# A change to a kernel

A Trainium2 kernel in raw Bass. Each change is traced through the code before it is run; then its result is given, and at the end why.

## The inputs

From the reference program:

~~~python
kernel_name = 'mk_sandwich_d1_jaxref_r4_3dfba7'
~~~

The reference program's inputs, by name, type and shape:

~~~text
L0_attn_hidden_states: float32 [16, 512, 512]
L0_attn_Wq_down: float32 [384, 512]
L0_attn_Wq_up: float32 [512, 384]
L0_attn_Wkv_down: float32 [128, 512]
L0_attn_k_up: float32 [16, 128, 32]
L0_attn_v_up: float32 [16, 128, 32]
L0_attn_Wo: float32 [512, 512]
L0_ffn_gate_up_packed: int32 [2816, 64]
L0_ffn_gate_up_scales: float16 [4, 2816]
L0_ffn_down_packed: int32 [512, 176]
L0_ffn_down_scales: float16 [11, 512]
~~~

## The kernel

This version passes the check below. Parts that the changes do not touch are left out, as marked.

~~~python
from contextlib import ExitStack
import concourse.bass as bass
import numpy as np
from concourse import mybir
B, L, D = 16, 512, 512
H, HD = 16, 32
RQ, RKV = 384, 128
I = 1408
P = 128
NT = L // P
KC = D // P
HG = P // HD
NG = H // HG
MI = I // P
GROUPS = D // P
UNITS = 2 * MI + MI
S_X, S_W, S_WQ, S_W4 = 2.0 ** 4, 2.0 ** 8, 2.0 ** 6, 2.0 ** 6
S_C, S_QK, S_V, S_H = 2.0 ** 4, 2.0 ** 4, 2.0 ** 6, 2.0 ** -8
S_SCORE = S_QK * S_QK
ROW_MAX = 1024.0
FP8_SCALE = 2.0 ** 6
EPS, RMS_EPS = 1e-5, 1e-6
COUNTS = {
    "dense": (0, 13, 43, 43), "freev": (0, 9, 31, 31), "freea": (0, 4, 12, 12), "spare": (0, 4, 8, 8),
    "sparefree": (0, 4, 8, 8), "hi": (0, 13, 17, 17),
    "mx": (0, 64, 64, 64), "low": (0, 64, 64, 64), "rowsum": (0, 64, 64, 64), "ln": (0, 2, 2, 2), "mh": (0, 2, 2, 2),
# ... lines 27 to 34 left out
ATT_JOBS = {"C": 0, "Q": 1, "K": 3, "Q1": 7, "V": 9}
BOTH_JOBS = {"WO": 0, "C": 4, "Q": 5, "K": 7, "Q1": 11, "V": 13, "F": 17, "D": 17 + 2 * MI}
FFN_JOBS = {"WO": 0, "F": 4, "D": 4 + 2 * MI}
TAKES = {"WO": "a", "C": "v", "Q": "v", "K": "v", "Q1": "v", "V": "a", "F": "v", "D": "a"}
HALF = H * NT // 2
AHEAD = 46
SLOTS = ([((2 * s, 2 * s + 1), ()) for s in range(AHEAD // 2)] +
         [((AHEAD + s,), (s,)) for s in range(H * NT - AHEAD)] +
         [((), (H * NT - AHEAD + 2 * s, H * NT - AHEAD + 2 * s + 1)) for s in range(AHEAD // 2)])
NS = len(SLOTS)
LN_SUMS, LN_SPLIT, LN_ROWS, LN_COPY = (16, 41), (16, 42), (19, 43), (20, 44)
LN2 = 0.6931471805599453
LN1_SLOT = 44
BEHIND = 4
THREE = 18
X_STAGES = 2
STEEP = 2
V_FIRST = 2
FIRST_UNITS = 4
UNIT_SLOT = [-1] * FIRST_UNITS + [2 * k for k in range(UNITS - FIRST_UNITS)]
DOWN_SLOT = 15
RING = 3
ACT_UNITS = [u for u in range(UNITS) if u < FIRST_UNITS or u % 2]
GU_PRODUCTS = 3 * KC
D_PRODUCTS = 3 * MI
D_FIRST = 18
F_FIRST = 24
D_TAIL = 12
PER_SLOT = [8] * (AHEAD // 2) + [5] * (H * NT - AHEAD) + [3.5] * (AHEAD // 2)
LN_AT = (16, 41)
PER_SLOT[17], PER_SLOT[18], PER_SLOT[41] = 11, 10, 11
UP_PRODUCTS = 2 * MI * GU_PRODUCTS
ALL_PRODUCTS = UP_PRODUCTS + NT * D_PRODUCTS
def cut(slot):
    todo = ALL_PRODUCTS - D_TAIL - F_FIRST
    return F_FIRST + int(todo * sum(PER_SLOT[:slot]) / sum(PER_SLOT) + 0.5)
def units_of(slot):
    return [u for u in range(UNITS) if UNIT_SLOT[u] == slot]
def act_units(u):
    return sum(1 for n in ACT_UNITS if n <= u)
def done(products):
    return next((s for s in range(NS) if cut(s + 1) >= products), NS) if products > F_FIRST else -2
def up_done(m, up):
    return done(GU_PRODUCTS * (2 * m + up + 1))
def down_done(i):
    return done(UP_PRODUCTS + (D_PRODUCTS + D_FIRST, 2 * D_PRODUCTS, 3 * D_PRODUCTS, 4 * D_PRODUCTS)[i])
def layer_program(nc, x, wq_down, wq_up_t, wkv_down_t, k_up_t, v_up_t, wo_t, gu_packed, gu_scales,
                  dn_packed, dn_scales, aug_q, aug_k, tri, eye32, eye16, eye_big, out):
    f32, f16, bf16 = mybir.dt.float32, mybir.dt.float16, mybir.dt.bfloat16
    i32, fp8 = mybir.dt.int32, mybir.dt.float8e4
    ACT, ALU = mybir.ActivationFunctionType, mybir.AluOpType
    ctx = ExitStack()
    with ctx:
        def sb(name, shape, dt):
            return ctx.enter_context(nc.sbuf_tensor(name, shape, dt))
        wq = sb("wq", [P, 2, KC, D], f16)
        wkv = sb("wkv", [P, 2, KC, RKV], f16)
        kup = sb("kup", [P, 2, D], f16)
        vup = sb("vup", [P, 2, D], f16)
        wo = sb("wo", [P, 2, KC, D], f16)
        wgu = sb("wgu", [P, 2, KC, 2 * I], f16)
        wdn = sb("wdn", [P, 2, MI, D], f16)
        xin = sb("xin", [P, NT, D], f32)
        GUW, DNW = 2 * MI * (D // 8), KC * (I // 8)
        W, NSC = GUW + DNW, 2 * MI * GROUPS + KC * MI
        late = sb("late", [P, 2 * W + NSC], f32)
        x1 = late[:, 0:NT * D].rearrange("p (a b) -> p a b", a=NT)
        stage = late[:, NT * D:NT * D + 2 * D].rearrange("p (a b) -> p a b", a=2)
        tb = late[:, NT * D + 2 * D:NT * D + 4 * D].rearrange("p (a b) -> p a b", a=2)
        ct = sb("ct", [P, 2, L], f16)
# ... lines 105 to 119 left out
        x2t = arena[:, X20:X20 + KC * L].bitcast(f16).rearrange("p (s a b) -> p s a b", s=2, a=KC)
        codes = late[:, 0:2 * W].bitcast(i32).rearrange("p (e w) -> p e w", e=2)
        codes8 = late[:, 0:2 * W].bitcast(fp8).rearrange("p (e w) -> p e w", e=2)
        sc32 = late[:, 2 * W:2 * W + NSC]
        packed = arena[:, O0:O0 + W].bitcast(i32)
        bits1 = arena[:, O0 + W:O0 + W + GUW].bitcast(i32)
        sc16 = arena[:, O0 + W + GUW:O0 + W + GUW + NSC // 2].bitcast(f16)
        WBLK0 = HT0 + 4 * NG * L // 2
        bits2 = arena[:, WBLK0:WBLK0 + GUW].bitcast(i32)
        AUG = 6
        wblk = arena[:, WBLK0:WBLK0 + RING * D].rearrange("p (r a b) -> p r a b", r=RING, a=4)
        raw = wgu[:, :, :, :].rearrange("p a b c -> p (a b c)").bitcast(f32)
        raw_wqd = raw[:, 0:3 * D].rearrange("p (a b) -> p a b", a=3)
        raw_wqu = raw[:, 3 * D:6 * D].rearrange("p (a b) -> p a b", a=3)
        raw_kup = raw[:, 6 * D:7 * D]
        raw_vup = raw[:, 7 * D:8 * D]
        raw_wkv = raw[:, 8 * D:9 * D].rearrange("p (a b) -> p a b", a=KC)
        raw_wo = raw[:, 9 * D:13 * D].rearrange("p (a b) -> p a b", a=KC)
        mmax = sb("mmax", [P, L], bf16)
        tri_sb = sb("tri_sb", [P, P], f16)
        oc = sb("oc", [P, L], f32)
        id32 = sb("id32", [P, P], f32)
        id16 = sb("id16", [P, P], f16)
        idbig = sb("idbig", [P, P], f16)
        ncol = sb("ncol", [P, H * NT], f32)
        scol = sb("scol", [P, H * NT], f32)
        lcol = sb("lcol", [P, H * NT], f32)
        mh = sb("mh", [P, 2, 3 * HALF], f16)
        mh32 = mh[:, :, 0:2 * HALF].bitcast(f32)
        mrow = sb("mrow", [3 * HALF, 2, P], f16)
        half = sb("half", [P, NT], f32)
        st6 = {n: sb("st6_" + n, [P, NT, 6], f32) for n in ("ln1", "ln2", "ln3", "lo")}
        mv = {n: sb("mv_" + n, [P, NT, 2], f32) for n in ("ln1", "ln2", "ln3", "lo")}
        ve = {n: sb("ve_" + n, [P, NT], f32) for n in ("ln1", "ln2", "ln3", "lo")}
        rs = {n: sb("rs_" + n, [P, NT], f32) for n in ("ln1", "ln2", "ln3", "lo")}
        def ps(name):
            return ctx.enter_context(nc.psum_tensor(name, [P, 512], f32))
        dense = [ps(f"dense{i}") for i in range(3)]
        low_bank = [ps(f"low{i}") for i in range(2)]
        score = [ps(f"score{i}") for i in range(2)]
        psO = ps("psO")
# ... lines 161 to 163 left out
        def prob_of(s):
            return probs[0 if s % 2 == 0 else 1 if s < X_STAGES else 2]
        def st_bank(e):
            return score[e % 2] if e < THREE else (score + low_bank[1:])[e % 3]
        def mx_bank(k):
            return spare[k % 4] if k < AHEAD else low_bank[k % 2]
        sem = {n: ctx.enter_context(nc.semaphore("s_" + n)) for n in COUNTS}
        s_wq = ctx.enter_context(nc.semaphore("s_wq"))
        s_w = ctx.enter_context(nc.semaphore("s_w"))
        s_wo = ctx.enter_context(nc.semaphore("s_wo"))
        s_gu = ctx.enter_context(nc.semaphore("s_gu"))
        s_dn = ctx.enter_context(nc.semaphore("s_dn"))
        s_dn_sc = ctx.enter_context(nc.semaphore("s_dn_sc"))
        s_dbits = ctx.enter_context(nc.semaphore("s_dbits"))
        s_wo_lo = ctx.enter_context(nc.semaphore("s_wo_lo"))
        s_id = ctx.enter_context(nc.semaphore("s_id"))
        s_zero_q = ctx.enter_context(nc.semaphore("s_zero_q"))
        s_zero_k = ctx.enter_context(nc.semaphore("s_zero_k"))
        s_const = ctx.enter_context(nc.semaphore("s_const"))
        s_aug = ctx.enter_context(nc.semaphore("s_aug"))
        s_passed_v = ctx.enter_context(nc.semaphore("s_passed_v"))
        s_passed_t = ctx.enter_context(nc.semaphore("s_passed_t"))
        s_mask = ctx.enter_context(nc.semaphore("s_mask"))
        s_half = ctx.enter_context(nc.semaphore("s_half"))
        s_bits = ctx.enter_context(nc.semaphore("s_bits"))
        s_prep_mm = ctx.enter_context(nc.semaphore("s_prep_mm"))
        s_prep_hi = ctx.enter_context(nc.semaphore("s_prep_hi"))
        s_prep_lo = ctx.enter_context(nc.semaphore("s_prep_lo"))
        s_raw_hi = ctx.enter_context(nc.semaphore("s_raw_hi"))
        s_raw_lo = ctx.enter_context(nc.semaphore("s_raw_lo"))
        s_blk = ctx.enter_context(nc.semaphore("s_blk"))
        s_own_hi = ctx.enter_context(nc.semaphore("s_own_hi"))
        def val(name, t, k):
            pre, n0, nb, n_last = COUNTS[name]
            if isinstance(t, int) and t == 0:
                return pre + k
            if isinstance(t, int) and t == B:
                return pre + n0 + nb * (B - 2) + n_last + k
            return nb * t + (pre + n0 - nb + k)
        def jobs(t):
            if isinstance(t, int) and t == 0:
                return ATT_JOBS
            return FFN_JOBS if isinstance(t, int) and t == B else BOTH_JOBS
        def job_f(t, m, up):
            return jobs(t)["F"] + 2 * m + up
        def job_q(t, g):
            return jobs(t)["Q"] + g if g < 2 else jobs(t)["Q1"] + g - 2
        def taken(eng, t, n):
            j = jobs(t)
            kind_of = lambda n: max((k for k in j if j[k] <= n), key=lambda k: j[k])
            who = TAKES[kind_of(n)] if n >= 0 else "a"
            count = sum(1 for i in range(n + 1) if TAKES[kind_of(i)] == who) if n >= 0 else n + 1
            eng.wait_ge(sem["free" + who], val("free" + who, t, count))
        def bank(t, n):
            j = jobs(t)
            if "F" in j and n >= j["F"]:
                return dense[(n - j["F"] + 1) % 3]
            return wide_dense[(n + (3 if isinstance(t, int) and t == 0 else 0)) % 4]
        def terms(w, a, n):
            out_ = []
            for c in range(n):
                out_ += [(w(0, c), a(0, c)), (w(0, c), a(1, c)), (w(1, c), a(0, c))]
            return out_
        def stack_q(queue, lo_g, hi_g, done):
            for slot, s in enumerate((0, 1, 0)):
                for a in range(HG):
                    queue.dma_start(
                        qst[HD * slot:HD * slot + HD, :, :].rearrange("p (g a) l -> p g a l", a=HG)[:, lo_g:hi_g, a, :],
                        qk[HD * a:HD * a + HD, s, lo_g:hi_g, :]).then_inc(sem[done], 16)
        def stack_k(queue, a):
            for slot, s in enumerate((0, 0, 1)):
                queue.dma_start(
                    kst[HD * slot:HD * slot + HD, :, :].rearrange("p (g a) l -> p g a l", a=HG)[:, :, a, :],
                    qk[HD * a:HD * a + HD, 2 + s, :, :]).then_inc(sem[f"kst{a}"], 16)
        def stacked_k(eng, t):
            for a in range(HG):
                eng.wait_ge(sem[f"kst{a}"], val(f"kst{a}", t, 48))
        def unit_src(u):
            if u < 2 * MI:
                return (codes8[:, :, 256 * u:256 * u + 256].rearrange("p e (g j) -> p e g j", g=4),
                        sc32[:, GROUPS * u:GROUPS * u + GROUPS])
            m = u - 2 * MI
            return (codes8[:, :, 4 * GUW:4 * W].rearrange("p e (g j) -> p e g j", g=4)[:, :, :, 64 * m:64 * m + 64],
                    sc32[:, 2 * MI * GROUPS:NSC].rearrange("p (g m) -> p g m", m=MI)[:, :, m])
        def unit_dst(u, s):
            if u < 2 * MI:
                return wgu[:, s, :, P * u:P * u + P]
            return wdn[:, s, u - 2 * MI, :].rearrange("p (a b) -> p a b", a=4)
        block = ctx.enter_context(nc.Block())
        @block.tensor
        def _(pe):
            def open_job(t, n):
                j = jobs(t)
                if "F" in j and n >= j["F"] + 3:
                    taken(pe, t, n - 3)
                elif "F" in j and n >= j["F"]:
                    taken(pe, t, (j["V"], j["V"] + 1, j["V"] + 3)[n - j["F"]] if "V" in j else (1, 2, 0)[n - j["F"]])
                elif n >= 4:
                    taken(pe, t, n - 4)
                elif not (isinstance(t, int) and t == 0):
                    if n == 3:
                        pe.wait_ge(sem["oh"], val("oh", t, 0))
                    else:
                        taken(pe, t, n - 3)
            def products(dst, tt, first=True, last=True):
                for k, (w, a) in enumerate(tt):
                    ins = nc.tensor.matmul(dst, w, a, start=first and k == 0, stop=last and k == len(tt) - 1)
                return ins
            def transposes(c, src):
                for i in range(NT):
                    ins = nc.tensor.transpose(spare[c][:, P * i:P * i + P], src(i), id32[:, :])
                ins.then_inc(sem["spare"], 1)
            def prepare():
                pe.wait_ge(s_wq, 32)
                for c in range(KC):
                    for r in range(3):
                        ins = nc.tensor.matmul(wide_dense[c][:, :], raw_wqd[:, r, P * c:P * c + P], raw_wqu[:, r, :],
                                               start=r == 0, stop=r == 2)
                    ins.then_inc(s_prep_mm, 1)
                pe.wait_ge(s_id, 16)
            def unit(u):
                pe.wait_ge(s_blk, u + 1)
                if u >= RING:
                    pe.wait_ge(s_prep_lo, KC + u - RING + 1)
                for g in range(4):
                    ins = nc.tensor.transpose(dense[u % RING][:, P * g:P * g + P], wblk[:, u % RING, g, :], id32[:, :])
                ins.then_inc(s_prep_mm, 1)
            def step(t, att, ffn, nxt):
# ... lines 292 to 319 left out
                    def job_products_q(g):
                        n = job_q(t, g)
                        open_job(t, n)
                        products(bank(t, n)[:, :],
                                 terms(lambda s, c: wq[:, s, c, P * g:P * g + P], lambda s, c: xt[:, s, c, :], KC)
                                 ).then_inc(sem["dense"], 1)
# ... lines 326 to 335 left out
                    def job_v(i):
                        open_job(t, j["V"] + i)
                        products(bank(t, j["V"] + i)[:, :],
                                 terms(lambda s, c: ct[:, s, P * i:P * i + P], lambda s, c: vup[:, s, :], 1)
                                 ).then_inc(sem["dense"], 1)
                    for i in range(V_FIRST):
                        job_v(i)
                if ffn:
                    for i in range(NT):
                        pe.wait_ge(sem["ln3"], val("ln3", t, i + 1))
                        for c in range(KC):
                            ins = nc.tensor.transpose(spare[c][:, P * i:P * i + P], xn2[:, i, P * c:P * c + P],
                                                      id32[:, :])
                            if i == NT - 1:
                                ins.then_inc(sem["spare"], 1)
                if att:
                    for i in range(V_FIRST, NT):
                        job_v(i)
                def ffn_up(m, up, a, b):
                    n = job_f(t, m, up)
                    if a == 0:
                        open_job(t, n)
                    col = I * up + P * m
                    tt = terms(lambda s, c: wgu[:, s, c, col:col + P], lambda s, c: x2t[:, s, c, :], KC)
                    for c in range(KC if m == 0 and not up else 0):
                        pe.wait_ge(sem["sparefree"], val("sparefree", t, (4 if att else 0) + c + 1))
                        products(bank(t, n)[:, :], tt[3 * c:3 * c + 2], c == 0, False)
                        ins = products(bank(t, n)[:, :], tt[3 * c + 2:3 * c + 3], False, c == KC - 1)
                    if m or up:
                        ins = products(bank(t, n)[:, :], tt[a:b], a == 0, b == GU_PRODUCTS)
                    if b == GU_PRODUCTS:
                        ins.then_inc(sem["dense"], 1)
                def ffn_down(i, a, b):
                    n = j["D"] + i
                    if a == 0:
                        open_job(t, n)
                    tt = terms(lambda s, m: ht[:, s, m, P * i:P * i + P], lambda s, m: wdn[:, s, m, :], MI)
                    pe.wait_ge(sem["hl"], val("hl", t, (b + 2) // 3))
                    ins = products(bank(t, n)[:, :], tt[a:b], a == 0, b == D_PRODUCTS)
                    if b == D_PRODUCTS:
                        ins.then_inc(sem["dense"], 1)
                def run(a, b):
                    start = 0
# ... lines 379 to 389 left out
                def lse_rows(part):
                    dst = (psO, low_bank[0])[part]
                    pe.wait_ge(sem["mh"], val("mh", t, part + 1))
                    nc.tensor.transpose(dst[0:3 * HALF, 0:P // 2].bitcast(f16), mh[:, part, :],
                                        id16[:, :]).then_inc(sem["mt"], 1)
                def maximum(k):
# ... lines 396 to 404 left out
                    nc.tensor.matmul(mx_bank(k)[:, 0:P * (i + 1)], qst[0:P - 3, h, P * i:P * i + P],
                                     kst[0:P - 3, h, 0:P * (i + 1)], start=True, stop=True).then_inc(sem["mx"], 1)
                def transposed(e):
                    s, a = e // HG, e % HG
                    h, kt = HG * (s // NT) + a, s % NT
                    wide = L - P * kt
                    if e == 0 or e == HALF:
                        pe.wait_ge(sem["mrow"], val("mrow", t, 48 if e == 0 else 96))
                    if e == THREE + 2:
                        pe.wait_ge(sem["rowsum"], val("rowsum", t, H * NT))
                    elif e >= 2:
                        pe.wait_ge(sem["exp"], val("exp", t, e - 1 if e < THREE + 2 else e - 2))
                    ins = nc.tensor.matmul(st_bank(e)[:, 0:wide], kst[:, h, P * kt:P * kt + P],
                                     qst[:, h, P * kt:L], start=True, stop=h >= STEEP)
                    if h < STEEP:
                        ins = nc.tensor.matmul(st_bank(e)[:, 0:P], idbig[:, :], tri_sb[:, :], start=False, stop=True)
                    ins.then_inc(sem["st"], 1)
                def values(s):
                    g, kt = s // NT, s % NT
                    wide = L - P * kt
                    pe.wait_ge(sem["keep"], val("keep", t, s + 1))
                    if kt == 0 and g > 0:
                        pe.wait_ge(sem["oh"], val("oh", t, g))
                    for a in range(HG):
                        ins = nc.tensor.matmul(psO[HD * a:HD * a + HD, P * kt:L],
                                               v[:, kt, HD * (HG * g + a):HD * (HG * g + a) + HD],
                                               prob_of(s)[:, a, 0:wide], start=kt == 0, stop=kt == NT - 1)
                    ins.then_inc(sem["pv"], 1)
                if not att:
                    for m in range(MI):
                        ffn_up(m, 0, 0, 12)
                        ffn_up(m, 1, 0, 12)
                    for i in range(NT):
                        ffn_down(i, 0, D_PRODUCTS)
                    return
                if ffn:
                    run(0, cut(0))
                if isinstance(t, int) and t == 0:
                    pe.wait_ge(s_aug, 80)
                    pe.wait_ge(s_const, 48)
                    pe.wait_ge(sem["freev"], val("freev", t, 9))
# ... lines 446 to 474 left out
        def _(act):
            def prepare():
                act.wait_ge(s_w, 48)
                for dst, src in ((wkv[:, 0, :, :], raw_wkv), (kup[:, 0, :], raw_kup), (vup[:, 0, :], raw_vup)):
                    nc.scalar.activation(dst, src, ACT.Copy, scale=S_W).then_inc(s_raw_hi, 1)
                for c in range(KC):
                    act.wait_ge(s_prep_mm, c + 1)
                    nc.scalar.activation(wq[:, 0, c, :], wide_dense[c][:, :], ACT.Copy, scale=S_WQ).then_inc(s_prep_hi, 1)
            def unit(u):
                if u in ACT_UNITS:
                    act.wait_ge(s_prep_mm, KC + u + 1)
                    nc.scalar.activation(unit_dst(u, 0), dense[u % RING][:, :].rearrange("p (a b) -> p a b", a=4),
                                         ACT.Copy).then_inc(s_prep_hi, 1)
            def step(t, att, ffn, nxt):
                j = jobs(t)
                n_spare = [0]
                def high(n, dst, scale):
                    act.wait_ge(sem["dense"], val("dense", t, n + 1))
                    nc.scalar.activation(dst, bank(t, n)[:, :], ACT.Copy, scale=scale).then_inc(sem["hi"], 1)
                def high_spare(c, dst, scale):
                    n_spare[0] += 1
                    act.wait_ge(sem["spare"], val("spare", t, n_spare[0]))
                    nc.scalar.activation(dst, spare[c][:, :], ACT.Copy, scale=scale).then_inc(sem["hi"], 1)
                def tanh(m):
                    if m >= 2:
                        act.wait_ge(sem["hl"], val("hl", t, m - 1))
                    n = job_f(t, m, 0)
                    act.wait_ge(sem["dense"], val("dense", t, n + 1))
                    nc.scalar.activation(tb[:, m % 2, :], bank(t, n)[:, :], ACT.Tanh,
                                         scale=0.5 / (S_X * S_W4)).then_inc(sem["tanh"], 1)
                def o_copy(g):
                    act.wait_ge(sem["pv"], val("pv", t, NT * g + NT))
                    if g or not (isinstance(t, int) and t == 0):
                        act.wait_ge(sem["ol"], val("ol", t, g))
                    nc.scalar.activation(oc[:, :], psO[:, :], ACT.Copy).then_inc(sem["oh"], 1)
                def row_sum(k):
                    wide = P * (k % NT + 1)
                    act.wait_ge(sem["low"], val("low", t, k + 1))
                    nc.scalar.activation(mx_bank(k)[:, 0:wide], mx_bank(k)[:, 0:wide], ACT.Exp, scale=-1.0,
                                         bias=ncol[:, k:k + 1], accum_out=scol[:, k:k + 1]).then_inc(sem["rowsum"], 1)
                def inverse_guess(part):
                    act.wait_ge(sem["guess"], val("guess", t, part + 1))
                    nc.scalar.activation(mh32[:, part, :], lcol[:, HALF * part:HALF * part + HALF], ACT.Exp,
                                         scale=-1.0).then_inc(sem["ln"], 1)
                def row_copy(part):
                    act.wait_ge(sem["mt"], val("mt", t, part + 1))
                    nc.scalar.activation(mrow[:, part, :], (psO, low_bank[0])[part][0:3 * HALF, 0:P // 2].bitcast(f16), ACT.Copy
                                         ).then_inc(sem["mrowc"], 1)
                def y_copy(i):
                    n = j["D"] + i
                    act.wait_ge(sem["dense"], val("dense", t, n + 1))
                    act.wait_ge(sem[f"out{i % 2}"], val(f"out{i % 2}", t, 16 * (i // 2)))
                    nc.scalar.activation(stage[:, i % 2, :], bank(t, n)[:, :], ACT.Copy).then_inc(sem["freea"], 1)
                if att:
                    for c in range(KC):
                        high_spare(c, xt[:, 0, c, :], S_X)
                if isinstance(t, int) and t == 0:
                    act.wait_ge(s_wo, 16)
                    nc.scalar.activation(wo[:, 0, :, :], raw_wo, ACT.Copy, scale=S_W).then_inc(s_raw_hi, 1)
                if ffn:
                    for i in range(NT):
                        n = j["WO"] + i
                        act.wait_ge(sem["dense"], val("dense", t, n + 1))
                        nc.scalar.activation(z[:, i, :], bank(t, n)[:, :], ACT.Copy).then_inc(sem["freea"], 1)
                if att:
                    high(j["C"], ct[:, 0, :], S_C / (S_X * S_W))
                    for g in range(2):
                        high(job_q(t, g), qk[:, 0, g, :], HD ** -0.5 * S_QK / (S_X * S_WQ))
                    for g in range(NG):
# ... lines 544 to 550 left out
                    if ffn:
                        act.wait_ge(sem["add2"], val("add2", t, 4))
                    def v_copy(i):
                        n = j["V"] + i
                        act.wait_ge(sem["dense"], val("dense", t, n + 1))
                        nc.scalar.activation(v[:, i, :], bank(t, n)[:, :], ACT.Copy,
                                             scale=S_V / (S_C * S_W)).then_inc(sem["freea"], 1)
                    for i in range(V_FIRST):
                        v_copy(i)
# ... lines 560 to 616 left out
        def _(dve):
            chain = [0]
            def link(t, ins):
                chain[0] += 1
                ins.then_inc(sem["chain"], 1)
            def apart():
                dve.sem_inc(s_passed_v, 1)
            def linked(t):
                dve.wait_ge(sem["chain"], chain[0] if t is None else val("chain", t, chain[0]))
            def moments(t, name, src, tiles, ready=None):
                for i in tiles:
                    if ready:
                        ready(i)
                    link(t, nc.vector.bn_stats(st6[name][:, i, :], src(i)))
                aggregate(t, name, tiles)
            def aggregate(t, name, tiles):
                linked(t)
                apart()
                for i in tiles:
                    link(t, nc.vector.bn_aggr(mv[name][:, i, :], st6[name][:, i, :]))
                linked(t)
            def normalise(name, dst, src, i):
                return nc.vector.tensor_scalar(dst, src, mv[name][:, i, 0:1], rs[name][:, i:i + 1],
                                               ALU.subtract, ALU.mult)
            def prepare():
# ... lines 642 to 644 left out
                moments(None, "ln1", lambda i: xin[:, i, :], range(NT))
                nc.vector.tensor_scalar(ve["ln1"][:, :], mv["ln1"][:, :, 1], EPS, None, ALU.add).then_inc(sem["ve"], 1)
                dve.wait_ge(sem["rs"], 1)
                for i in range(NT):
                    normalise("ln1", xin[:, i, :], xin[:, i, :], i).then_inc(sem["ln1"], 1)
                for n, (dst, src, hi) in enumerate(((wkv[:, 1, :, :], raw_wkv, wkv[:, 0, :, :]),
                                                    (kup[:, 1, :], raw_kup, kup[:, 0, :]),
                                                    (vup[:, 1, :], raw_vup, vup[:, 0, :]))):
                    dve.wait_ge(s_raw_hi, n + 1)
                    nc.vector.scalar_tensor_tensor(dst, src, S_W, hi, ALU.mult, ALU.subtract).then_inc(s_raw_lo, 1)
                for c in range(KC):
                    dve.wait_ge(s_prep_hi, c + 1)
                    nc.vector.scalar_tensor_tensor(wq[:, 1, c, :], wide_dense[c][:, :], S_WQ, wq[:, 0, c, :],
                                                   ALU.mult, ALU.subtract).then_inc(s_prep_lo, 1)
            def decode(piece):
                ts = nc.vector.tensor_scalar
                words, low3, sign = packed[:, 0:GUW], bits1[:, :], bits2[:, :]
                if piece == 0:
                    dve.wait_ge(s_gu, 32)
                    ts(low3, words, 0x07070707, 2, ALU.bitwise_and, ALU.logical_shift_left).then_inc(s_bits, 1)
                    ts(sign, words, 0x08080808, 4, ALU.bitwise_and, ALU.logical_shift_left).then_inc(s_bits, 1)
                    dve.wait_ge(s_bits, 2)
                    nc.vector.tensor_tensor(codes[:, 0, 0:GUW], low3, sign, ALU.bitwise_or).then_inc(s_bits, 1)
                elif piece == 1:
                    dve.wait_ge(s_bits, 3)
                    ts(low3, words, 0x70707070, 2, ALU.bitwise_and, ALU.logical_shift_right).then_inc(s_bits, 1)
                    ts(sign, words, -0x7F7F7F80, None, ALU.bitwise_and).then_inc(s_bits, 1)
                else:
                    dve.wait_ge(s_bits, 5)
                    nc.vector.tensor_tensor(codes[:, 1, 0:GUW], low3, sign, ALU.bitwise_or).then_inc(s_bits, 1)
                    ts(sc32[:, 0:2 * MI * GROUPS], sc16[:, 0:2 * MI * GROUPS], FP8_SCALE * S_W4, None,
                       ALU.mult).then_inc(s_bits, 1)
            def decode_down():
                ts = nc.vector.tensor_scalar
                words, low3, sign = packed[:, GUW:W], bits1[:, 0:DNW], packed[:, 0:DNW]
                dve.wait_ge(s_dn, 16)
                dve.wait_ge(s_bits, 7)
                ts(low3, words, 0x07070707, 2, ALU.bitwise_and, ALU.logical_shift_left).then_inc(s_dbits, 1)
                ts(sign, words, 0x08080808, 4, ALU.bitwise_and, ALU.logical_shift_left).then_inc(s_dbits, 1)
                dve.wait_ge(s_dbits, 2)
                nc.vector.tensor_tensor(codes[:, 0, GUW:W], low3, sign, ALU.bitwise_or).then_inc(s_dbits, 1)
                dve.wait_ge(s_dbits, 3)
                ts(low3, words, 0x70707070, 2, ALU.bitwise_and, ALU.logical_shift_right).then_inc(s_dbits, 1)
                ts(sign, words, -0x7F7F7F80, None, ALU.bitwise_and).then_inc(s_dbits, 1)
                dve.wait_ge(s_dbits, 5)
                nc.vector.tensor_tensor(codes[:, 1, GUW:W], low3, sign, ALU.bitwise_or).then_inc(s_dbits, 1)
                dve.wait_ge(s_dn_sc, 16)
                ts(sc32[:, 2 * MI * GROUPS:NSC], sc16[:, 2 * MI * GROUPS:NSC], FP8_SCALE * S_W4, None,
                   ALU.mult).then_inc(s_dbits, 1)
            def unit(u):
                bank_ = dense[u % RING][:, :].rearrange("p (a b) -> p a b", a=4)
                if u in ACT_UNITS:
                    dve.wait_ge(s_prep_hi, KC + act_units(u))
                else:
                    dve.wait_ge(s_prep_mm, KC + u + 1)
                    nc.vector.tensor_scalar(unit_dst(u, 0), bank_, 1.0, None, ALU.mult).then_inc(s_own_hi, 1)
                    dve.wait_ge(s_own_hi, u + 1 - act_units(u))
                nc.vector.scalar_tensor_tensor(unit_dst(u, 1), bank_, 1.0, unit_dst(u, 0),
                                               ALU.mult, ALU.subtract).then_inc(s_prep_lo, 1)
            def step(t, att, ffn, nxt):
                j = jobs(t)
                chain[0] = 0
                n_ve = [0]
                n_spare = [0]
                his = {"P1": 0, "C": 4, "Q": 5, "K": 7, "Q1": 11, "X2": 13 if att else 0}
                def low(kind, i, dst, scale, hi):
                    if kind in ("P1", "X2"):
                        n_spare[0] += 1
# ... lines 713 to 718 left out
                    dve.wait_ge(sem["hi"], val("hi", t, his[kind] + i + 1))
                    nc.vector.scalar_tensor_tensor(dst, src[:, :], scale, hi, ALU.mult, ALU.subtract).then_inc(done, 1)
                def ask_rstd(name):
                    n_ve[0] += 1
                    scale = {"ln1": 1.0, "ln2": (S_V * S_W) ** 2, "ln3": 1.0}[name]
                    nc.vector.tensor_scalar(ve[name][:, :], mv[name][:, :, 1], EPS * scale, None,
                                            ALU.add).then_inc(sem["ve"], 1)
                def gate(m):
                    n = job_f(t, m, 0)
                    dve.wait_ge(sem["tanh"], val("tanh", t, m + 1))
                    nc.vector.scalar_tensor_tensor(tb[:, m % 2, :], tb[:, m % 2, :], 1.0, bank(t, n)[:, :],
                                                   ALU.add, ALU.mult).then_inc(sem["freev"], 1)
                def up(m):
                    n = job_f(t, m, 1)
                    dve.wait_ge(sem["dense"], val("dense", t, n + 1))
                    taken(dve, t, job_f(t, m, 0))
                    nc.vector.scalar_tensor_tensor(tb[:, m % 2, :], tb[:, m % 2, :], S_H / (2 * (S_X * S_W4) ** 2),
                                                   bank(t, n)[:, :], ALU.mult, ALU.mult).then_inc(sem["freev"], 1)
                def h_high(m):
                    taken(dve, t, job_f(t, m, 1))
                    if m in (0, 2) and att:
                        name = "qstk0" if m == 0 else "qstk1"
                        dve.wait_ge(sem[name], val(name, t, 192))
                    if m == 8 and att:
                        stacked_k(dve, t)
                    nc.vector.tensor_scalar(ht[:, 0, m, :], tb[:, m % 2, :], 1.0, None, ALU.mult).then_inc(sem["hh"], 1)
                def o_split(g):
                    dve.wait_ge(sem["oh"], val("oh", t, g + 1))
                    link(t, nc.vector.tensor_scalar(ot[:, 0, g, :], oc[:, :], 1.0, None, ALU.mult))
                    linked(t)
                    nc.vector.scalar_tensor_tensor(ot[:, 1, g, :], oc[:, :], 1.0, ot[:, 0, g, :],
                                                   ALU.mult, ALU.subtract).then_inc(sem["ol"], 1)
                def guess_logs(part):
                    at = slice(HALF * part, HALF * part + HALF)
                    dve.wait_ge(sem["rowsum"], val("rowsum", t, HALF * (part + 1)))
                    nc.vector.tensor_scalar(lcol[:, at], scol[:, at].bitcast(i32), LN2 * 2.0 ** -23, 0.03 - 127 * LN2,
                                            ALU.mult, ALU.add).then_inc(sem["guess"], 1)
                def finish_logs(part):
                    at = slice(HALF * part, HALF * part + HALF)
# ... lines 758 to 792 left out
                def y_norm(i):
                    dve.wait_ge(sem["rs"], val("rs", t, n_y[0] + i + 1))
                    q, rstd = ve["lo"][:, i:i + 1], rs["lo"][:, i:i + 1]
                    link(t, nc.vector.scalar_tensor_tensor(q, mv["lo"][:, i, 0:1], rstd, ve["ln2"][:, i:i + 1],
                                                           ALU.mult, ALU.add))
                    linked(t)
                    nc.vector.tensor_scalar(stage[:, i % 2, :], stage[:, i % 2, :], rstd, q,
                                            ALU.mult, ALU.subtract).then_inc(sem["yn"], 1)
# ... lines 801 to 819 left out
                def q_low(g):
                    kind, i = ("Q", g) if g < 2 else ("Q1", g - 2)
                    low(kind, i, qk[:, 1, g, :], HD ** -0.5 * S_QK / (S_X * S_WQ), qk[:, 0, g, :])
                def k_low(g):
                    low("K", g, qk[:, 3, g, :], S_QK / (S_C * S_W), qk[:, 2, g, :])
                def ln3_stats(i):
                    dve.wait_ge(sem["add2"], val("add2", t, i + 1))
                    link(t, nc.vector.bn_stats(st6["ln3"][:, i, :], x1[:, i, :]))
# ... lines 828 to 934 left out
                step(t, True, True, t < B - 1)
            step(B, False, True, False)
        @block.gpsimd
        def _(pool):
            def power(t, name, k, i0=0, i1=NT):
                pool.wait_ge(sem["ve"], k if t is None else val("ve", t, k))
                nc.gpsimd.tensor_tensor(rs[name][:, i0:i1], ve[name][:, i0:i1], half[:, 0:i1 - i0],
                                        ALU.pow).then_inc(sem["rs"], 1)
            def unit(u):
                pool.wait_ge(s_bits, 7)
                if u >= 2 * MI:
                    pool.wait_ge(s_dbits, 7)
                if u >= RING:
                    pool.wait_ge(s_prep_mm, KC + u - RING + 1)
                src, scales = unit_src(u)
                nc.gpsimd.tensor_tensor(wblk[:, u % RING, :, :].rearrange("p g (j e) -> p e g j", e=2), src,
                                        scales.unsqueeze(1).unsqueeze(3).broadcast_to([P, 2, 4, 64]),
                                        ALU.mult).then_inc(s_blk, 1)
            def step(t, att, ffn, nxt):
                k = 0
                if ffn:
                    power(t, "ln2", 1)
                    power(t, "ln3", 2)
                    k = 2
                n_y = (2 if ffn else 0) + (1 if nxt else 0)
                def h_low(m):
                    if m == 0 and att:
                        stacked_k(pool, t)
                    pool.wait_ge(sem["hh"], val("hh", t, m + 1))
                    nc.gpsimd.tensor_tensor(ht[:, 1, m, :], tb[:, m % 2, :], ht[:, 0, m, :],
                                            ALU.subtract).then_inc(sem["hl"], 1)
                def y_add(i):
                    pool.wait_ge(sem["yn"], val("yn", t, i + 1))
                    nc.gpsimd.tensor_tensor(stage[:, i % 2, :], stage[:, i % 2, :], x1[:, i, :],
                                            ALU.add).then_inc(sem["po"], 1)
                n_series = [0]
                def term(ins):
                    n_series[0] += 1
                    ins.then_inc(sem["series"], 1)
                def settled():
                    pool.wait_ge(sem["series"], val("series", t, n_series[0]))
                def guess_logs(part):
                    at = slice(HALF * part, HALF * part + HALF)
                    pool.wait_ge(sem["rowsum"], val("rowsum", t, HALF * (part + 1)))
                    nc.gpsimd.tensor_scalar(lcol[:, at], scol[:, at].bitcast(i32), LN2 * 2.0 ** -23, 0.03 - 127 * LN2,
                                            ALU.mult, ALU.add).then_inc(sem["guess"], 1)
                def finish_logs(part):
                    at = slice(HALF * part, HALF * part + HALF)
# ... lines 983 to 1008 left out
                    settled()
                    nc.gpsimd.tensor_tensor(h3, log, h2, ALU.subtract).then_inc(sem["mh"], 1)
                def keep_causal(s):
                    pool.wait_ge(sem["exp"], val("exp", t, HG * s + HG))
                    diagonal = prob_of(s)[:, :, 0:P]
                    nc.gpsimd.affine_select(out=diagonal, in_=diagonal, compare_op=ALU.is_ge, fill=0.0, base=0,
                                            pattern=[[0, HG], [1, P]], channel_multiplier=-1).then_inc(sem["keep"], 1)
                if not att:
                    for m in range(MI):
                        h_low(m)
                    for i in range(NT):
                        power(t, "lo", n_y + i + 1, i, i + 1)
                        y_add(i)
                    return
                if isinstance(t, int) and t == 0:
                    for u in range(RING):
                        unit(u)
                for slot, (low_tiles, exp_tiles) in enumerate(SLOTS):
                    if isinstance(t, int) and t == 0:
                        for u in range(RING, UNITS):
                            if max(0, UNIT_SLOT[u - RING]) == slot:
                                unit(u)
                    if slot == LN_SUMS[0]:
                        guess_logs(0)
                        finish_logs(0)
# ... lines 1034 to 1070 left out
            def step(t, att, ffn, nxt):
                j = jobs(t)
                if att:
                    half_g = NG // 2
                    taken(sp, t, job_q(t, half_g - 1))
                    stack_q(nc.sync, 0, half_g, "qstk0")
                    taken(sp, t, j["K"] + NG - 1)
                    for a in range(HG):
                        if not (isinstance(t, int) and t == 0 and a % 2):
                            stack_k(nc.sync, a)
                    taken(sp, t, job_q(t, NG - 1))
                    stack_q(nc.sync, half_g, NG, "qstk1")
                    for part in range(2):
                        if part == 1 and nxt:
                            sp.wait_ge(sem["pv"], val("pv", t, X_STAGES))
                            sp.dma_start(xin[:, :, :], rows(x[t + 1, :, :])).then_inc(sem["xin"], 16)
                        sp.wait_ge(sem["mrowc"], val("mrowc", t, part + 1))
                        for n in range(3):
                            sp.dma_start(qst[P - 3 + n:P - 2 + n, H // 2 * part:H // 2 * part + H // 2, :]
                                         .rearrange("p h (i q) -> p (h i) q", q=P),
                                         mrow[HALF * n:HALF * n + HALF, part, :]).then_inc(sem["mrow"], 16)
                if isinstance(t, int) and t == 0:
                    sp.wait_ge(s_blk, UNITS)
                    for i in range(NT):
                        sp.dma_start(x1[:, i, :], x[0, P * i:P * i + P, :]).then_inc(sem["xres"], 16)
                if ffn:
                    for i in range(NT):
                        sp.wait_ge(sem["po"], val("po", t, i + 1))
                        sp.dma_start(out[t - 1, P * i:P * i + P, :], stage[:, i % 2, :]).then_inc(sem[f"out{i % 2}"], 16)
                        if att:
                            sp.dma_start(x1[:, i, :], x[t, P * i:P * i + P, :]).then_inc(sem["xres"], 16)
# ... lines 1102 to 1151 left out
def kernel(L0_attn_hidden_states, L0_attn_Wq_down, L0_attn_Wq_up, L0_attn_Wkv_down, L0_attn_k_up, L0_attn_v_up,
# ... lines 1153 to 1168 left out
    aps = {n: nc.dram_tensor(n, v.shape, mybir.dt.from_np(v.dtype), kind="ExternalInput").ap() for n, v in arrays.items()}
    out = nc.dram_tensor("out", (B, L, D), mybir.dt.float32, kind="ExternalOutput").ap()
# ... lines 1171 to 1175 left out
~~~

## The check

Each version is built for the chip and then run in the instruction-level simulator with its race detector on. The run must end, and the outputs must be finite and agree with the reference within bounds. A version can fail by a data race, a semaphore race, a deadlock, NaN or inf, wrong values, a read of memory that it has not written, or a refusal by the build. The simulator fills memory that was never written with NaN and refuses most reads of bytes that still belong to an earlier tile.

## Change 1, to the kernel above

~~~diff
--- before.py
+++ after.py
@@ -14,7 +14,7 @@
 MI = I // P
 GROUPS = D // P
 UNITS = 2 * MI + MI
-S_X, S_W, S_WQ, S_W4 = 2.0 ** 4, 2.0 ** 8, 2.0 ** 6, 2.0 ** 6
+S_X, S_W, S_WQ, S_W4, S_GU = 2.0 ** 4, 2.0 ** 8, 2.0 ** 6, 2.0 ** 6, 2.0 ** 4
 S_C, S_QK, S_V, S_H = 2.0 ** 4, 2.0 ** 4, 2.0 ** 6, 2.0 ** -8
 S_SCORE = S_QK * S_QK
 ROW_MAX = 1024.0
@@ -44,7 +44,7 @@
 NS = len(SLOTS)
 LN_SUMS, LN_SPLIT, LN_ROWS, LN_COPY = (16, 41), (16, 42), (19, 43), (20, 44)
 LN2 = 0.6931471805599453
-LN1_SLOT = 44
+LN1_SLOT = 43
 BEHIND = 4
 THREE = 18
 X_STAGES = 2
@@ -55,10 +55,11 @@
 DOWN_SLOT = 15
 RING = 3
 ACT_UNITS = [u for u in range(UNITS) if u < FIRST_UNITS or u % 2]
-GU_PRODUCTS = 3 * KC
+GU_PRODUCTS = 3 * KC - 1
+LIFT = 8
 D_PRODUCTS = 3 * MI
 D_FIRST = 18
-F_FIRST = 24
+F_FIRST = 22
 D_TAIL = 12
 PER_SLOT = [8] * (AHEAD // 2) + [5] * (H * NT - AHEAD) + [3.5] * (AHEAD // 2)
 LN_AT = (16, 41)
@@ -92,7 +93,7 @@
         kup = sb("kup", [P, 2, D], f16)
         vup = sb("vup", [P, 2, D], f16)
         wo = sb("wo", [P, 2, KC, D], f16)
-        wgu = sb("wgu", [P, 2, KC, 2 * I], f16)
+        wgu = sb("wgu", [P, 2 * KC - 1, 2 * I], f16)
         wdn = sb("wdn", [P, 2, MI, D], f16)
         xin = sb("xin", [P, NT, D], f32)
         GUW, DNW = 2 * MI * (D // 8), KC * (I // 8)
@@ -128,7 +129,7 @@
         bits2 = arena[:, WBLK0:WBLK0 + GUW].bitcast(i32)
         AUG = 6
         wblk = arena[:, WBLK0:WBLK0 + RING * D].rearrange("p (r a b) -> p r a b", r=RING, a=4)
-        raw = wgu[:, :, :, :].rearrange("p a b c -> p (a b c)").bitcast(f32)
+        raw = wgu[:, :, :].rearrange("p a b -> p (a b)").bitcast(f32)
         raw_wqd = raw[:, 0:3 * D].rearrange("p (a b) -> p a b", a=3)
         raw_wqu = raw[:, 3 * D:6 * D].rearrange("p (a b) -> p a b", a=3)
         raw_kup = raw[:, 6 * D:7 * D]
@@ -148,6 +149,13 @@
         mh32 = mh[:, :, 0:2 * HALF].bitcast(f32)
         mrow = sb("mrow", [3 * HALF, 2, P], f16)
         half = sb("half", [P, NT], f32)
+        sizes = sb("sizes", [P, 2 * MI, GROUPS], f32)
+        pos_part = sb("pos_part", [P, 2 * MI, GROUPS], f32)
+        rows_of = sb("rows_of", [P, 4, 2 * MI], f32)
+        logs = sb("logs", [P, 2, 2 * MI], f32)
+        divisor = sb("divisor", [P, 2 * MI], f32)
+        gate_scale = sb("gate_scale", [P, MI], f32)
+        h_scale = sb("h_scale", [P, MI], f32)
         st6 = {n: sb("st6_" + n, [P, NT, 6], f32) for n in ("ln1", "ln2", "ln3", "lo")}
         mv = {n: sb("mv_" + n, [P, NT, 2], f32) for n in ("ln1", "ln2", "ln3", "lo")}
         ve = {n: sb("ve_" + n, [P, NT], f32) for n in ("ln1", "ln2", "ln3", "lo")}
@@ -186,6 +194,7 @@
         s_mask = ctx.enter_context(nc.semaphore("s_mask"))
         s_half = ctx.enter_context(nc.semaphore("s_half"))
         s_bits = ctx.enter_context(nc.semaphore("s_bits"))
+        s_norm = ctx.enter_context(nc.semaphore("s_norm"))
         s_prep_mm = ctx.enter_context(nc.semaphore("s_prep_mm"))
         s_prep_hi = ctx.enter_context(nc.semaphore("s_prep_hi"))
         s_prep_lo = ctx.enter_context(nc.semaphore("s_prep_lo"))
@@ -247,7 +256,7 @@
                     sc32[:, 2 * MI * GROUPS:NSC].rearrange("p (g m) -> p g m", m=MI)[:, :, m])
         def unit_dst(u, s):
             if u < 2 * MI:
-                return wgu[:, s, :, P * u:P * u + P]
+                return wgu[:, KC * s:2 * KC - 1 if s else KC, P * u:P * u + P]
             return wdn[:, s, u - 2 * MI, :].rearrange("p (a b) -> p a b", a=4)
         block = ctx.enter_context(nc.Block())
         @block.tensor
@@ -356,11 +365,11 @@
                     if a == 0:
                         open_job(t, n)
                     col = I * up + P * m
-                    tt = terms(lambda s, c: wgu[:, s, c, col:col + P], lambda s, c: x2t[:, s, c, :], KC)
+                    tt = terms(lambda s, c: wgu[:, KC * s + c, col:col + P], lambda s, c: x2t[:, s, c, :], KC - 1)
+                    tt += [(wgu[:, KC - 1, col:col + P], x2t[:, s, KC - 1, :]) for s in range(2)]
                     for c in range(KC if m == 0 and not up else 0):
                         pe.wait_ge(sem["sparefree"], val("sparefree", t, (4 if att else 0) + c + 1))
-                        products(bank(t, n)[:, :], tt[3 * c:3 * c + 2], c == 0, False)
-                        ins = products(bank(t, n)[:, :], tt[3 * c + 2:3 * c + 3], False, c == KC - 1)
+                        ins = products(bank(t, n)[:, :], tt[3 * c:3 * c + 3], c == 0, c == KC - 1)
                     if m or up:
                         ins = products(bank(t, n)[:, :], tt[a:b], a == 0, b == GU_PRODUCTS)
                     if b == GU_PRODUCTS:
@@ -501,7 +510,7 @@
                     n = job_f(t, m, 0)
                     act.wait_ge(sem["dense"], val("dense", t, n + 1))
                     nc.scalar.activation(tb[:, m % 2, :], bank(t, n)[:, :], ACT.Tanh,
-                                         scale=0.5 / (S_X * S_W4)).then_inc(sem["tanh"], 1)
+                                         scale=gate_scale[:, m:m + 1]).then_inc(sem["tanh"], 1)
                 def o_copy(g):
                     act.wait_ge(sem["pv"], val("pv", t, NT * g + NT))
                     if g or not (isinstance(t, int) and t == 0):
@@ -531,6 +540,8 @@
                 if isinstance(t, int) and t == 0:
                     act.wait_ge(s_wo, 16)
                     nc.scalar.activation(wo[:, 0, :, :], raw_wo, ACT.Copy, scale=S_W).then_inc(s_raw_hi, 1)
+                if isinstance(t, int) and t == 1:
+                    act.wait_ge(s_norm, 19)
                 if ffn:
                     for i in range(NT):
                         n = j["WO"] + i
@@ -672,13 +683,11 @@
                 else:
                     dve.wait_ge(s_bits, 5)
                     nc.vector.tensor_tensor(codes[:, 1, 0:GUW], low3, sign, ALU.bitwise_or).then_inc(s_bits, 1)
-                    ts(sc32[:, 0:2 * MI * GROUPS], sc16[:, 0:2 * MI * GROUPS], FP8_SCALE * S_W4, None,
-                       ALU.mult).then_inc(s_bits, 1)
             def decode_down():
                 ts = nc.vector.tensor_scalar
                 words, low3, sign = packed[:, GUW:W], bits1[:, 0:DNW], packed[:, 0:DNW]
                 dve.wait_ge(s_dn, 16)
-                dve.wait_ge(s_bits, 7)
+                dve.wait_ge(s_bits, 6)
                 ts(low3, words, 0x07070707, 2, ALU.bitwise_and, ALU.logical_shift_left).then_inc(s_dbits, 1)
                 ts(sign, words, 0x08080808, 4, ALU.bitwise_and, ALU.logical_shift_left).then_inc(s_dbits, 1)
                 dve.wait_ge(s_dbits, 2)
@@ -699,7 +708,8 @@
                     dve.wait_ge(s_prep_mm, KC + u + 1)
                     nc.vector.tensor_scalar(unit_dst(u, 0), bank_, 1.0, None, ALU.mult).then_inc(s_own_hi, 1)
                     dve.wait_ge(s_own_hi, u + 1 - act_units(u))
-                nc.vector.scalar_tensor_tensor(unit_dst(u, 1), bank_, 1.0, unit_dst(u, 0),
+                groups = KC - 1 if u < 2 * MI else 4
+                nc.vector.scalar_tensor_tensor(unit_dst(u, 1), bank_[:, 0:groups, :], 1.0, unit_dst(u, 0)[:, 0:groups, :],
                                                ALU.mult, ALU.subtract).then_inc(s_prep_lo, 1)
             def step(t, att, ffn, nxt):
                 j = jobs(t)
@@ -732,7 +742,7 @@
                     n = job_f(t, m, 1)
                     dve.wait_ge(sem["dense"], val("dense", t, n + 1))
                     taken(dve, t, job_f(t, m, 0))
-                    nc.vector.scalar_tensor_tensor(tb[:, m % 2, :], tb[:, m % 2, :], S_H / (2 * (S_X * S_W4) ** 2),
+                    nc.vector.scalar_tensor_tensor(tb[:, m % 2, :], tb[:, m % 2, :], h_scale[:, m:m + 1],
                                                    bank(t, n)[:, :], ALU.mult, ALU.mult).then_inc(sem["freev"], 1)
                 def h_high(m):
                     taken(dve, t, job_f(t, m, 1))
@@ -941,7 +951,8 @@
                 nc.gpsimd.tensor_tensor(rs[name][:, i0:i1], ve[name][:, i0:i1], half[:, 0:i1 - i0],
                                         ALU.pow).then_inc(sem["rs"], 1)
             def unit(u):
-                pool.wait_ge(s_bits, 7)
+                pool.wait_ge(s_bits, 6)
+                pool.wait_ge(s_norm, 19)
                 if u >= 2 * MI:
                     pool.wait_ge(s_dbits, 7)
                 if u >= RING:
@@ -950,6 +961,38 @@
                 nc.gpsimd.tensor_tensor(wblk[:, u % RING, :, :].rearrange("p g (j e) -> p e g j", e=2), src,
                                         scales.unsqueeze(1).unsqueeze(3).broadcast_to([P, 2, 4, 64]),
                                         ALU.mult).then_inc(s_blk, 1)
+            def divisors():
+                n = [0]
+                def put(ins, settle=True):
+                    n[0] += 1
+                    ins.then_inc(s_norm, 1)
+                    if settle:
+                        pool.wait_ge(s_norm, n[0])
+                scales16 = sc16[:, 0:2 * MI * GROUPS].rearrange("p (u g) -> p u g", g=GROUPS)
+                scales = sc32[:, 0:2 * MI * GROUPS].rearrange("p (u g) -> p u g", g=GROUPS)
+                wide, last, power2, inverse = (rows_of[:, k, :] for k in range(4))
+                pool.wait_ge(s_gu, 32)
+                put(nc.gpsimd.memset(inverse, -1.0), False)
+                put(nc.gpsimd.tensor_scalar(scales, scales16, FP8_SCALE * S_GU, None, ALU.mult), False)
+                put(nc.gpsimd.tensor_scalar(sizes[:, :, :], scales16, -1.0, 0.0, ALU.mult, ALU.max), False)
+                put(nc.gpsimd.tensor_scalar(pos_part[:, :, :], scales16, 0.0, None, ALU.max))
+                put(nc.gpsimd.tensor_tensor(sizes[:, :, :], sizes[:, :, :], pos_part[:, :, :], ALU.add))
+                put(nc.gpsimd.tensor_tensor(pos_part[:, :, 0:2], sizes[:, :, 0:2], sizes[:, :, 2:4], ALU.add), False)
+                put(nc.gpsimd.tensor_scalar(last, sizes[:, :, GROUPS - 1], 2.0 ** -26, None, ALU.max))
+                put(nc.gpsimd.tensor_tensor(wide, pos_part[:, :, 0], pos_part[:, :, 1], ALU.add))
+                put(nc.gpsimd.tensor_scalar(logs[:, :, :], rows_of[:, 0:2, :].bitcast(i32), 2.0 ** -23, None, ALU.mult))
+                put(nc.gpsimd.tensor_tensor(wide, logs[:, 0, :], logs[:, 1, :], ALU.subtract))
+                put(nc.gpsimd.tensor_scalar(wide, wide, 127.0 - LIFT, 127.0, ALU.add, ALU.max))
+                put(nc.gpsimd.tensor_scalar(power2.bitcast(i32), wide, 1.0, None, ALU.mult))
+                put(nc.gpsimd.tensor_scalar(power2.bitcast(i32), power2.bitcast(i32), 2.0 ** 23, None, ALU.mult))
+                put(nc.gpsimd.tensor_tensor(divisor[:, :], last, power2, ALU.mult))
+                put(nc.gpsimd.tensor_tensor(inverse, divisor[:, :], inverse, ALU.pow))
+                put(nc.gpsimd.tensor_tensor(scales, scales, inverse.unsqueeze(2).broadcast_to([P, 2 * MI, GROUPS]),
+                                            ALU.mult), False)
+                put(nc.gpsimd.tensor_scalar(gate_scale[:, :], divisor[:, 0:MI], 0.5 / (S_X * S_GU), None, ALU.mult))
+                put(nc.gpsimd.tensor_scalar(divisor[:, 0:MI], divisor[:, 0:MI], S_H / (2 * (S_X * S_GU) ** 2), None,
+                                            ALU.mult))
+                put(nc.gpsimd.tensor_tensor(h_scale[:, :], divisor[:, 0:MI], divisor[:, MI:2 * MI], ALU.mult))
             def step(t, att, ffn, nxt):
                 k = 0
                 if ffn:
@@ -1021,6 +1064,7 @@
                         y_add(i)
                     return
                 if isinstance(t, int) and t == 0:
+                    divisors()
                     for u in range(RING):
                         unit(u)
                 for slot, (low_tiles, exp_tiles) in enumerate(SLOTS):
~~~

### Trace

1. The hunks, in order.
- Constants: S_GU = 16, LN1_SLOT 44 to 43, GU_PRODUCTS 12 to 11, LIFT = 8, F_FIRST 24 to 22.
- `wgu` shrinks to [P, 7, 2816] f16, and `raw` is re-viewed over it.
- New SBUF tensors: sizes, pos_part, rows_of, logs, divisor, gate_scale, h_scale. New semaphore: s_norm.
- `unit_dst` addresses seven rows. `ffn_up` uses 11 products.
- ACT: the `tanh` scale becomes a pointer, and a wait on s_norm 19 is added at t == 1.
- - DVE: the sc32 multiply is dropped from decode (s_bits total 7 to 6), `decode_down` waits for 6, the low part of a unit with `u < 2 * MI` covers three groups, and `up` uses h_scale.
- Pool: `unit` waits s_bits 6 and s_norm 19. `divisors()` is added before the first units.

2. Space and the raw view. wgu loses 2816 * 2 = 5632 bytes per partition. The new tensors add 352 * 3 + 176 + 88 + 44 + 44 = 1408 bytes, so the total falls. `raw` has 7 * 2816 / 2 = 9856 words, and its last use ends at 13 * 512 = 6656. Row KC*s + c has the same flat offset as the old (s, c), so which unit overwrites which raw bytes is unchanged. The missing row 7 lies past word 9856.

3. Does the s_bits count still meet its waits? Piece 0 gives 3, piece 1 gives 2 and piece 2 gives 1, so the total is 6. `pool.wait_ge(s_bits, 6)` and `dve.wait_ge(s_bits, 6)` are both reachable. The sixth increment is on the tensor_tensor that reads `sign` (bits2), which shares bytes with wblk, so a unit's write to wblk still comes after the last read of bits2. Any s_bits wait in the omitted lines is unseen.

4. The s_norm count. The puts are: memset 1, scales 2, sizes 3, pos_part 4 (settled), abs 5, pair sums 6, last 7 (settled), wide 8, logs 9, difference 10, clamp 11, integer 12, shift 13, divisor 14, inverse 15, scales 16, gate_scale 17 (settled), divisor 18, h_scale 19. That is 19, as awaited. The Trainium skill's GPSIMD page warns that consecutive Pool instructions are no barrier between cores. Here every dependent pair has a settled put between them: 8 reads pos_part from 6 after the wait for 7, and 18 overwrites divisor after the wait for 17.

5. Are sc16's bytes loaded, and do they stay put? `pool.wait_ge(s_gu, 32)` is the same guard the DVE used before its own read. Could DVE overwrite that arena range in t = 0? If the O0 range carries `ot`, `o_split` waits on oh, which follows pv, which follows keep. Pool increments keep in `keep_causal`, after `divisors()` has settled. That chain orders it.

6. Legality and arithmetic. All new operands are in SBUF and start at partition 0, so Pool touches no PSUM. `sizes` becomes max(-x, 0) + max(x, 0) = |x|. rows 0:2 of rows_of hold wide and last, and both are written before the bitcast read. The exponent is at least 127, and its product with 2^23 fits int32. `last` is at least 2^-26, so pow with -1 is finite.
The high part is bounded by 6 * 16 * ratio. The ratio is at most about 2^8.6 with rounding (36.8k) or 2^9.1 with truncation (about 52k), both below 65504. In the last group scale/divisor is ± a power of two up to rounding, so fp16 holds the weight exactly and dropping its low part loses nothing.

7. Scale bookkeeping. Column `I * up + P * m` is unit MI*up + m. The matmul output partition is that unit's row, so divisor[:, m] and divisor[:, MI + m] are the right columns. gate_scale carries 0.5/(S_X*S_GU) and h_scale carries both divisors and S_H/(2(S_X*S_GU)^2). The values agree. ACT reads gate_scale after s_norm 19. DVE's `up` follows the tanh chain, so h_scale is ordered too.

8. PE products in the mixed steps. `tt` has 3*(KC-1) + 2 = 11 entries. For m = 0, up = 0 the slices are 0:3, 3:6, 6:9 and 9:12, the last holding two, with stop at c = 3. F_FIRST = 22 = 2 * 11, so cut(0) = 22 covers exactly the first two jobs. UP_PRODUCTS = 22 * 11 = 242. The body of `run` is partly left out; from the shown constants it splits on GU_PRODUCTS.

9. Are all callers of `ffn_up` on 11? The closing step is printed and no hunk alters it:
`if not att:` / `for m in range(MI):` / `ffn_up(m, 0, 0, 12)` / `ffn_up(m, 1, 0, 12)`.
With b = 12 the function ends in `if b == GU_PRODUCTS: ins.then_inc(sem["dense"], 1)`, and 12 == 11 is false. The slice tt[0:12] silently yields all 11 products, so nothing raises while the kernel is built. For m = 0, up = 0 the four sub-calls run with stop at c == 3, yet no increment follows. For the others `last` is also False.

10. Following t = B = 16. The step is reached: DVE's printed `step(B, False, True, False)` and Pool's `if not att` branch match this PE branch. jobs(16) is FFN_JOBS: WO 0..3, F 4, D 26. The four WO products raise dense to base + 4. ACT's tanh(0) waits `sem["dense"] >= val("dense", t, n + 1)` with n = 4, so base + 5.
PE issues job 4 with no increment, then job 5 with none. Job 6 is the last opened through the early branch. Job 7 calls taken(pe, t, 4), which needs freev from `gate(0)`. gate(0) waits tanh, and tanh(0) waits dense base + 5. PE's later dense increments, in ffn_down, lie behind that wait. PE, ACT and DVE are stuck in a cycle, and Pool waits for hh.

11. Could some other dense increment fill the gap? In this step the printed increments come only from products and `ffn_down`, both in PE program order, and PE stands at job 7. None arrives.

12. The LN1_SLOT move by one slot affects omitted code on several engines through one shared constant. The printed lines do not show a conflict, and they cannot decide it fully.

13. Weighing. The new divisor arithmetic, its semaphores and its layouts hold. The leftover literal 12 in the last step stops the dense increments on every schedule, so steps 0 to 15 should run and step 16 should never finish. A hang is the forecast, ahead of any possible effect of the LN1_SLOT shift.

Verdict before the run: it deadlocks (chance of passing: 3 in 100).

### Result

The version deadlocked.

~~~text
DeadlockException: Deadlock detected!
simulate(): machine quiescent with 55 timeline(s) still parked — deadlock:
  core 0 I-15624: parked on SemWait { wait: SyncWait { sync_type: semaphore, id: 101, ant_name: Some("s_freev"), wait_mode: sem_ge_imm, wait_value: Some(475), wait_reg: None }, receive_overhead_ns: 29 }
  core 0 I-1564
~~~

## Trying a fix

Steps 9 and 10 found this fault. The parked wait on `s_freev` for 475 is job 7's `taken(pe, t, 4)`: 9 + 31 * 14 + 31 + 1 = 475 at t = 16. The second entry is cut off. Both literals 12 must follow `GU_PRODUCTS`.

~~~diff
--- before.py
+++ after.py
@@ -442,6 +442,6 @@
                 if not att:
                     for m in range(MI):
-                        ffn_up(m, 0, 0, 12)
-                        ffn_up(m, 1, 0, 12)
+                        ffn_up(m, 0, 0, GU_PRODUCTS)
+                        ffn_up(m, 1, 0, GU_PRODUCTS)
                     for i in range(NT):
                         ffn_down(i, 0, D_PRODUCTS)
~~~

With b = 11 each of the 22 jobs closes its group and raises `dense` once, so `tanh(0)`, `gate(0)` and job 7 can proceed, and the count before `ffn_down` is whole. The patch adds no wait and no memory. What remains is what the hang may have hidden: the final numerical comparison of the reduced products, and the left-out lines that use `LN1_SLOT` and `cut`. Both look sound, so a pass is likely. Chance of passing: 88 in 100.

The patched version passed the check.

The run confirms that both calls now reach the increment of `dense`, that step 16 ends, and that the outputs with 11 products per job agree within the bounds. It does not test the `LN1_SLOT` move or `divisors()` alone, and the patched version was not run on a chip. The patch cures the fault and gives up no overlap and no part of the change. The printed code shows no other place to mend.

## Why change 1 failed

The deciding rule comes from the code: a wait needs an increment that some engine issues. The increment in `ffn_up` is issued only where `b == GU_PRODUCTS`, so the call that finishes a job has to pass that same value as its end; a call that stops earlier leaves the increment to a later one. Before the change `GU_PRODUCTS` was 12, and the literal in the closing step was equal to it. A chip would hang too, since the increment is absent from the program.

The trace in hindsight. The forecast of a hang was right, and steps 9 and 10 decided it.

Step 5 rested on a guess about what shares the `O0` range. Step 8 relied on the body of `run`, which is left out, and step 12 left `LN1_SLOT = 43` open. The patched version keeps the code of all three and passes, so the simulator found no fault in them. It also keeps `divisors()`, its 19 increments and the scales of step 7.

To carry over. When a change alters a count constant that gates a semaphore increment by equality, check every caller for the old value as a literal, above all in the peeled last step, since a Python slice past the end raises nothing.
